# Graph layer: edge messages, windowed scatter sum, MLP, two normalizations

A Trainium2 kernel in raw Bass, and a series of changes to it. Each change is traced through the code, then its result is given.

Edges are taken in slots of four 128-edge tiles, ten slots an iteration. In each slot the Tensor queue forms the edge term with `linear`, the Vector queue adds gathered rows of `x` in `add_x`, the Scalar queue applies ReLU, and a one-hot matmul sums the messages into a 64-column window that `add_window` adds to `accT`. In the slots named by `SORTED`, outside the first and last iterations, two of the four tiles are not gathered by DMA; `pick`, `keep_rows`, `join` and `take` build them from `x3`, three bf16 parts of `x`, with selection matrices that `select` writes. Each step's `pick` stands two slots ahead of the slot that `STEPS` lists it under (`LEAD = 2`). Semaphore counts such as `s_pre`, `s_msg`, `s_st1`, `s_rows`, `s_join` and `s_took` order the queues, and the MLP and the normalizations follow.

## The inputs

The reference program's inputs, by name, type and shape:

~~~text
x: float32 [6250, 128]
src: int32 [200000]
dst: int32 [200000]
edge_attr_64: float32 [200000, 64]
L0_gnn_We: float32 [64, 128]
L0_gnn_be: float32 [128]
L0_gnn_W1: float32 [128, 128]
L0_gnn_b1: float32 [128]
L0_gnn_W2: float32 [128, 128]
L0_gnn_b2: float32 [128]
L0_gnn_gamma: float32 [128]
L0_gnn_beta: float32 [128]
L0_gnn_eps: float32 []
~~~

## The kernel

This version passes the check below. Parts that the changes do not touch are left out, as marked.

~~~python
import concourse.bass as bass
from concourse import mybir
from contextlib import ExitStack
def gine_layer_kernel(
    nc: bass.Bass,
    x: bass.AP,
    xt: bass.AP,
    src_loop: bass.AP,
    src_row: bass.AP,
    src_col: bass.AP,
    dst_tiles: bass.AP,
    dst_last: bass.AP,
    eat: bass.AP,
    we: bass.AP,
    be: bass.AP,
    w1: bass.AP,
    b1: bass.AP,
    w2: bass.AP,
    b2: bass.AP,
    gamma: bass.AP,
    beta: bass.AP,
    eps: bass.AP,
    out: bass.AP,
):
# ... lines 25 to 27 left out
    f16 = mybir.dt.float16
    ALU = mybir.AluOpType
    ACT = mybir.ActivationFunctionType
    AX = mybir.AxisListType
    P = 128
    N, HID = x.shape
    EDIM, E = eat.shape
    K = EDIM + 1
    EPS = 1e-5
    GROUP = 4
    WIN = 64
    SPAN = src_loop.shape[2] // GROUP
    PARTS = 2
    SLOTS = SPAN * PARTS
    TILES = SPAN * GROUP
    ITERS = src_loop.shape[0] // PARTS
    FULL = E // P
    REST = E - FULL * P
    GE = GROUP * P
    LOOPED = ITERS * SLOTS
    LASTT = FULL - LOOPED * GROUP
    GROUPS = LOOPED + 1
    LASTG = LOOPED
    assert 0 <= LASTT < GROUP and REST > 0
    NBLK = -(-N // P)
    BANKW = 512
    GBLK = -(-GROUPS // P)
    START = 1
    PIECE = -(-NBLK // 4)
    PIECES = [(b, min(PIECE, NBLK - b)) for b in range(0, NBLK, PIECE)]
    NQ = len(PIECES)
    SORTED = (4, 9)
    STEPS = (((0,), (1,)), ((2,), ()), ((3,), (4,)), ((5,), ()), ((6,), ()),
             ((7,), (8,)), ((9,), ()), ((10,), (11,)), ((12,), ()), ((13,), ()))
    NS = len(SORTED)
    HALF = 2
    EDGES = HALF * P
    CAP = 32
    NPAIR = -(-NBLK // 2)
    PAIRS = 4
    NTILE = -(-NPAIR // PAIRS)
    ROTATE = 2
    LEAD = 2
    NSTEP = NS * NTILE
    FIRST = tuple(q for k in range(NS) for q in range(SLOTS) if k * NTILE in STEPS[q][0])
    GAP = tuple((FIRST[k] - FIRST[k - 1]) % SLOTS for k in range(NS))
    LOWT = 3
    LOWP = LOWT * PAIRS
    assert len(FIRST) == NS and (NPAIR - LOWP) * CAP <= 416
    FAR = 8192.0
    AHEAD = 1
    CH = 484
    EARLY = 12
    EARLY_N = EARLY * CH
    TAIL = (N - EARLY_N) // 4 * 2
    CHUNKS = [(c * CH, CH) for c in range(EARLY)] + [(EARLY_N, TAIL), (EARLY_N + TAIL, N - EARLY_N - TAIL)]
    BATCHES = [(0, 4), (4, 8), (12, 8), (20, 8), (28, 8), (36, 8), (44, 5)]
    BY_ACT = 4
    assert BATCHES[-1][0] + BATCHES[-1][1] == NBLK and N < FAR and EDGES <= 2 * P
    BANK = BANKW
    WALL = -(-N // BANK)
    SPLIT = [(0, 7), (7, WALL)]
    ctx = ExitStack()
    with ctx:
        def sb(name, shape, dt=fp32):
            return ctx.enter_context(nc.sbuf_tensor(name, shape, dt))
        def sem(name):
            return ctx.enter_context(nc.semaphore(name))
# ... lines 96 to 157 left out
        SEL1 = NPAIR * 2 * CAP
        SEL2 = NTILE * EDGES
        spare = iota_all[:, :].bitcast(bf16)
        SETS = [(halves, 4096), (halves, 4096 + SEL1 + SEL2), (spare, 4800)][0:NS]
        sel1 = [m[:, a:a + SEL1].rearrange("p (b u r) -> p b u r", u=2, r=CAP) for m, a in SETS]
        sel2 = [m[:, a + SEL1:a + SEL1 + SEL2].rearrange("p (t e) -> p t e", t=NTILE) for m, a in SETS]
        assert 4096 + 2 * (SEL1 + SEL2) <= 2 * N and 4 * BANK + NTILE * 3 * HID <= 4800
        rows3 = iota_all[:, 2 * BANK:2 * BANK + NTILE * 3 * HID // 2].bitcast(bf16)\
            .rearrange("p (t a h) -> p t a h", t=NTILE, a=3)
        g_idx = sb("g_idx", [P, 1], i32)
        g_ea = sb("g_ea", [K, P])
# ... lines 169 to 172 left out
        ps = ctx.enter_context(nc.psum_tensor("ps", [P, 8, BANK], fp32))
# ... lines 174 to 179 left out
        def low_of_pairs(a, b):
            return ps[:, 4, 0:(b - a) * CAP]
        def ps_lin(k):
            return ps[:, k, :].rearrange("p (t n) -> p t n", t=GROUP)
        def ps_win():
            return ps[:, 2, 0:WIN]
        def ps_rows(p):
            return ps[:, (3, 7)[p % ROTATE], 0:3 * HID]
        s_xrow = sem("s_xrow")
        s_part = [sem("s_hi"), sem("s_mid")]
        s_rest = [sem("s_rest"), sem("s_least")]
        s_src = sem("s_src")
        s_own = sem("s_own")
# ... lines 193 to 207 left out
        s_const = sem("s_const")
        s_apart = sem("s_apart")
        s_small = sem("s_small")
        s_dst = sem("s_dst")
# ... lines 212 to 243 left out
        s_lift = sem("s_lift")
        s_zt = sem("s_zt")
        s_stat = sem("s_stat")
        s_var = sem("s_var")
        s_lsd = sem("s_lsd")
        s_inv = sem("s_inv")
        s_shift = sem("s_shift")
        s_y = [sem(f"s_y{n}") for n in range(len(BATCHES))]
        s_out = sem("s_out")
        block = ctx.enter_context(nc.Block())
        def wait_apart(eng, semaphore, value):
            eng.wait_ge(semaphore, value)
            eng.sem_inc(s_apart, 1)
        LAST = [(j, P) for j in range(LASTT)] + [(LASTT, REST)]
        LAST_E0 = LASTG * GE
        def spans(i):
            return not isinstance(i, int) or START <= i < ITERS - AHEAD
        def special(i, g):
            return g in SORTED and spans(i)
        def batch(j, k):
            return (j - START) * NS + k
        def at_step(j, p):
            return (j - START) * NSTEP + p
        def frame(i, g, x):
            q = g + LEAD + x
            return (i, q) if q < SLOTS else (i + 1, q - SLOTS)
        def starting(i, g, x):
            j, q = frame(i, g, x)
            return [(j, k) for k in range(NS) if FIRST[k] == q and spans(j)]
        def steps(i, g, x, part):
            j, q = frame(i, g, x)
            return [(j, p, (j, p - 1) if p else (j - 1, NSTEP - 1)) for p in STEPS[q][part]]
        def gathered(i, g):
            if special(i, g):
                return i * (16 * (GROUP - HALF)) + 16 * (GROUP - HALF + HALF * START)
            if g in SORTED and i >= START:
                return (i + 1) * (16 * GROUP) - 16 * HALF * (ITERS - AHEAD - START)
            return (i + 1) * (16 * GROUP)
        def before(i, g):
            if isinstance(i, int):
                return gathered(i - 1, g)
            if special(i, g):
                return i * (16 * (GROUP - HALF)) + 16 * HALF * START
            return i * (16 * GROUP)
        def run(eng, iteration):
            for i in range(START + 1):
                iteration(i)
            with eng.Fori(START + 1, ITERS - AHEAD - 1) as i:
                iteration(i)
            for i in range(ITERS - AHEAD - 1, ITERS):
                iteration(i)
        def flags_at(i, g):
            return isinstance(i, int) and i == ITERS - 1 and g == 5
        def flags(eng):
            eng.wait_ge(s_flag, 2)
            return (eng.value_load(flag[0:1, 0:1], min_val=0, max_val=1),
                    eng.value_load(flag[0:1, 1:2], min_val=0, max_val=1))
        def early(i, g):
            if not isinstance(i, int) or i < ITERS - AHEAD:
                return []
            at = (i - (ITERS - AHEAD)) * SLOTS + g
            return [c for c in range(EARLY) if c * (AHEAD * SLOTS) // EARLY == at]
        LATE = (ITERS - AHEAD) * SLOTS - 2
        def bank1(c):
            return 4 if c < EARLY else 4 + c % 2
        def bank2(c):
            return 5 if c < EARLY else 6 + c % 2
        def shared(n):
            return (0, 0, 4, 0, 4, 4, 1)[n]
        def zt(b, rows):
            return ps[0:rows, b // 4 % 8, b % 4 * P:(b % 4 + 1) * P]
        @block.sync
        def _(sp):
            def load_idx(i, h):
                sp.dma_start(idxb[h][:, :], src_loop[PARTS * i + h]).then_inc(s_idx[h], 16)
            def load_ea(i, h):
                sp.dma_start(ea[h][0:EDIM, :], eat[:, bass.ds((PARTS * i + h) * (TILES * P), TILES * P)])\
                  .then_inc(s_ea[h], 16)
# ... lines 322 to 332 left out
            def iteration(i):
                if isinstance(i, int) and i == 0:
                    return
                for h in range(PARTS):
                    for g in range(h * SPAN, (h + 1) * SPAN):
                        wait_apart(sp, s_xg[g], before(i, g))
                    load_idx(i, h)
                    wait_apart(sp, s_lin, (i - 1) * SLOTS + (h + 1) * SPAN)
                    load_ea(i, h)
            run(sp, iteration)
            sp.wait_ge(s_lin, (ITERS - 1) * SLOTS + SPAN)
            sp.dma_start(ea[0][0:EDIM, 0:E - LAST_E0], eat[:, LAST_E0:E]).then_inc(s_ea[0], 16)
            sp.wait_ge(s_flag, 1)
            general = sp.value_load(flag[0:1, 0:1], min_val=0, max_val=1)
            with sp.If(general > 0):
                def tile(t, r, n):
                    wait_apart(sp, g_sum, n * len(SPLIT))
                    sp.dma_start(g_idx[0:r, :], src_col[bass.ds(t * P, r), :]).then_inc(g_load, 16)
                    sp.dma_start(g_ea[0:EDIM, 0:r], eat[:, bass.ds(t * P, r)]).then_inc(g_load, 16)
                sp.dma_start(g_idx[0:P, :], src_col[0:P, :]).then_inc(g_load, 16)
                sp.dma_start(g_ea[0:EDIM, 0:P], eat[:, 0:P]).then_inc(g_load, 16)
                with sp.Fori(1, FULL) as t:
                    tile(t, P, t)
                tile(FULL, REST, FULL)
            for n, (b0, nb) in enumerate(BATCHES):
                sp.wait_ge(s_y[n], 1 + (shared(n) > 0))
                whole = nb if (b0 + nb) * P <= N else nb - 1
                sp.dma_start(out[b0 * P:(b0 + whole) * P, :].rearrange("(b p) h -> p b h", p=P),
                             y[:, b0:b0 + whole, :]).then_inc(s_out, 16)
                if whole < nb:
                    rows = N - (b0 + whole) * P
                    sp.dma_start(out[(b0 + whole) * P:N, :], y[0:rows, b0 + whole, :]).then_inc(s_out, 16)
            sp.wait_ge(s_out, 16 * (len(BATCHES) + (N % P > 0)))
        @block.gpsimd
        def _(pool):
            pool.memset(ident[:, :], 0.0).then_inc(s_const, 1)
            pool.iota(iota_i[:, :], pattern=[[1, P]], base=0, channel_multiplier=0).then_inc(s_const, 1)
            pool.iota(node[:, :], pattern=[[P, NBLK]], base=0, channel_multiplier=1).then_inc(s_const, 1)
            pool.wait_ge(s_const, 3)
            pool.affine_select(out=ident[:, :], in_=ident[:, :], compare_op=ALU.not_equal, fill=1.0,
                               base=0, pattern=[[-1, P]], channel_multiplier=1).then_inc(s_const, 1)
            def gather(slot, j, rows, index, done):
                pool.indirect_dma_start(
                    out=xg[0:rows, slot, j, :], out_offset=None, in_=x,
                    in_offset=bass.IndirectOffsetOnAxis(ap=index, axis=0)).then_inc(done, 16)
            def iteration(i):
                for g in range(SLOTS):
                    h, at = divmod(g * GROUP, TILES)
                    if at == 0:
                        wait_apart(pool, s_idx[h], (i + 1) * 16)
                    if not isinstance(i, int) or i:
                        wait_apart(pool, s_pre, (i - 1) * SLOTS + g + 1)
                    for j in range(GROUP - HALF * special(i, g)):
                        gather(g, j, P, idxb[h][:, at + j:at + j + 1], s_xg[g])
            run(pool, iteration)
            pool.wait_ge(s_last, 16 * len(LAST))
            pool.wait_ge(s_pre, (ITERS - 1) * SLOTS + 1)
            for j, r in LAST:
                gather(0, j, r, idx_last[0:r, j:j + 1], s_xg[0])
            pool.wait_ge(s_flag, 1)
            general = pool.value_load(flag[0:1, 0:1], min_val=0, max_val=1)
            with pool.If(general > 0):
                pool.wait_ge(s_h2[0], EARLY)
                pool.iota(iota_all[:, 0:N].bitcast(i32), pattern=[[1, N]], base=0, channel_multiplier=0)\
                    .then_inc(g_const, 1)
                def tile(r, n):
                    wait_apart(pool, g_load, (n + 1) * 32)
                    pool.indirect_dma_start(
                        out=g_xg[0:r, :], out_offset=None, in_=x,
                        in_offset=bass.IndirectOffsetOnAxis(ap=g_idx[0:r, :], axis=0)).then_inc(g_gat, 16)
                with pool.Fori(0, FULL) as t:
                    tile(P, t)
                tile(REST, FULL)
            pool.wait_ge(s_bn, 2)
            for n in range(BY_ACT, len(BATCHES)):
                b0, nb = BATCHES[n]
                a, b = b0 * P, min(N, (b0 + nb) * P)
                pool.tensor_scalar(accT[:, a:b], h2[:, a:b], bn_scale, bn_shift, ALU.mult, ALU.add)\
                    .then_inc(s_lift, 1)
                pool.wait_ge(s_lift, n - BY_ACT + 1)
                pool.tensor_scalar_max(accT[:, a:b], accT[:, a:b], 0.0).then_inc(s_relu[1], 1)
        @block.scalar
        def _(act):
# ... lines 416 to 434 left out
            def hidden(c, z):
                act.wait_ge(s_m1[z], c + 1)
                if c >= 2:
                    act.wait_ge(s_m2[z], c - 1)
                w = CHUNKS[c][1]
                act.activation(h1[:, c % 2, 0:w], ps[:, bank1(c), 0:w], ACT.Relu, bias=b1s).then_inc(s_h1[z], 1)
            def second(c, z):
                act.wait_ge(s_m2[z], c + 1)
                c0, w = CHUNKS[c]
                act.activation(h2[:, c0:c0 + w], ps[:, bank2(c), 0:w], ACT.Identity, bias=b2s)\
                   .then_inc(s_h2[z], 1)
            def part(q, which):
                if which:
                    act.wait_ge(s_rest[0], q + 1)
                else:
                    act.wait_ge(s_xrow, 32)
                a, b = PIECES[q][0], sum(PIECES[q])
                act.activation(x3[:, a:b, which, :], xrow[:, a:b, :], ACT.Copy).then_inc(s_part[which], 1)
            def keep_slots(j, k):
                b = batch(j, k)
                act.wait_ge(s_slot, b + 1)
                if not isinstance(b, int) or b:
                    act.wait_ge(s_sel2, 2 * b)
                act.activation(slotS[:, :], slot_at, ACT.Copy).then_inc(s_slotS, 1)
            def keep_rows(j, p):
                t, n = p % NTILE, at_step(j, p)
                act.wait_ge(s_st1, n + 1)
                if not isinstance(n, int) or n >= NTILE:
                    act.wait_ge(s_join, n - NTILE + 1)
                r = min(P, (NPAIR - t * PAIRS) * CAP)
                act.activation(rows3[0:r, t, :, :].rearrange("p a h -> p (a h)"), ps_rows(p)[0:r, :], ACT.Copy)\
                   .then_inc(s_rows, 1)
            def take(j, p):
                act.wait_ge(s_join, at_step(j, p) + 1)
                act.activation(xg[:, SORTED[p // NTILE], GROUP - HALF:GROUP, :], found, ACT.Copy).then_inc(s_took, 1)
            def keep(i, g, x, part):
                for j, p, (jb, pb) in steps(i, g, x, part):
                    if spans(j):
                        keep_rows(j, p)
                    if p % NTILE == 0 and spans(jb):
                        take(jb, pb)
            held = []
            def iteration(i):
                for g in range(SLOTS):
                    n = i * SLOTS + g
                    k = g % 2
                    act.wait_ge(s_pre, n + 1)
                    act.activation(msg[:, k, :, :], msg[:, k, :, :], ACT.Relu).then_inc(s_msg, 1)
                    if isinstance(i, int) and i == START - 1 and g < 2 * NQ:
                        part(g // 2, g % 2)
                    keep(i, g, 1, 1)
                    for j, b in starting(i, g, 4):
                        keep_slots(j, b)
                    keep(i, g, 2, 0)
                    for c in early(i, g):
                        if c == 0:
                            act.wait_ge(s_small, 16 * 6)
                        hidden(c, 0)
                        if c:
                            second(c - 1, 0)
                    if flags_at(i, g):
                        held.extend(flags(act))
            run(act, iteration)
            general, redo = held
            second(EARLY - 1, 0)
            act.wait_ge(s_pre, LASTG + 1)
            k = LASTG % 2
            act.activation(msg[:, k, 0:LASTT, :], msg[:, k, 0:LASTT, :], ACT.Relu).then_inc(s_msg, 1)
            act.activation(msg[0:REST, k, LASTT, :], msg[0:REST, k, LASTT, :], ACT.Relu).then_inc(s_msg, 1)
            with act.If(redo > 0):
                act.wait_ge(s_st, EARLY)
                for c in range(EARLY):
                    hidden(c, 1)
                    second(c, 1)
            for c in range(EARLY, len(CHUNKS)):
                hidden(c, 0)
                if c > EARLY:
                    second(c - 1, 0)
            second(len(CHUNKS) - 1, 0)
            act.wait_ge(s_bn, 1)
            act.activation(bn_sd, bn_var, ACT.Sqrt, bias=epsc[:, 0:1]).then_inc(s_sd, 1)
            act.wait_ge(s_bn, 2)
            def normed(n):
                b0, nb = BATCHES[n]
                a, b = b0 * P, min(N, (b0 + nb) * P)
                act.activation(accT[:, a:b], h2[:, a:b], ACT.Relu, scale=bn_scale, bias=bn_shift)\
                   .then_inc(s_relu[0], 1)
            def deviation(n):
                b0, nb = BATCHES[n]
                act.wait_ge(s_var, n + 1)
                act.activation(ln[:, DEV, b0:b0 + nb], ln[:, VAR, b0:b0 + nb], ACT.Sqrt, bias=epsc[:, 0:1],
                               scale=1.0 / HID).then_inc(s_lsd, 1)
# ... lines 527 to 542 left out
        def _(dve):
            done = [0]
            def step(ins):
                done[0] += 1
                ins.then_inc(s_pro, 1)
                dve.wait_ge(s_pro, done[0])
# ... lines 549 to 590 left out
            def excess():
                step(dve.tensor_reduce(over[:, 0:1], rel[:, 0:FULL], AX.X, ALU.max))
                step(dve.tensor_tensor(over[0:REST, 0:1], over[0:REST, 0:1], rel[0:REST, FULL:FULL + 1], ALU.max))
                dve.nop().then_inc(s_tr, 1)
            def settle():
                dve.wait_ge(s_tr, 7)
                step(dve.tensor_reduce(overT[0:1, 0:1], ps[0:1, 7, 0:P], AX.X, ALU.max))
                step(dve.tensor_scalar(flagf[0:1, 0:1], overT[0:1, 0:1], float(WIN), None, ALU.is_ge))
                dve.tensor_copy(flag[0:1, 0:1], flagf[0:1, 0:1]).then_inc(s_flag, 1)
                step(dve.tensor_reduce(flagf[0:1, 1:2], base[0:1, LATE:GROUPS], AX.X, ALU.min))
                step(dve.tensor_scalar(flagf[0:1, 2:3], flagf[0:1, 1:2], float(EARLY_N), None, ALU.is_lt))
                step(dve.tensor_tensor(flagf[0:1, 3:4], flagf[0:1, 2:3], flagf[0:1, 0:1], ALU.max))
                dve.tensor_copy(flag[0:1, 1:2], flagf[0:1, 3:4]).then_inc(s_flag, 1)
            def constants():
                dve.wait_ge(s_const, 4)
                dve.tensor_tensor(tri[:, :], iota_i[:, :], node[:, 0:1].to_broadcast([P, P]), ALU.is_gt)
                dve.tensor_copy(identh[:, :], ident[:, :])
                dve.memset(onesb[:, :], 1.0)
                dve.tensor_scalar(starts[:, :], iota[:, 0:NPAIR], float(CAP), None, ALU.mult)
                dve.tensor_copy(nodeu[:, :, :], nodes[:, 0:2].unsqueeze(2).to_broadcast([P, 2, CAP]))
            def split_sources():
                dve.wait_ge(s_src, 16)
                step(dve.tensor_scalar(part_all, src_all, 0x7fffff00, 3, ALU.bitwise_and, ALU.logical_shift_right))
                step(dve.tensor_copy(start_of, part_all))
                step(dve.tensor_scalar(part_all, src_all, 255, None, ALU.bitwise_and))
                step(dve.tensor_copy(low_of, part_all))
            dve.nop().then_inc(s_tr, 1)
            def one_hot(n, k, first):
                if not first:
                    dve.wait_ge(s_win, n - 1)
                t0 = n * GROUP
                dve.tensor_tensor(
                    hot[:, k, :, :],
                    rel[:, bass.ds(t0, GROUP)].unsqueeze(2).to_broadcast([P, GROUP, WIN]),
                    iota.unsqueeze(1).to_broadcast([P, GROUP, WIN]), ALU.is_equal).then_inc(s_hot, 1)
            def add_x(i, g, n, first):
                dve.wait_ge(s_lin, n + 1)
                dve.wait_ge(s_xg[g], gathered(i, g))
                if special(i, g):
                    dve.wait_ge(s_took, batch(i, SORTED.index(g)) + 1)
                dve.tensor_tensor(msg[:, g % 2, :, :], ps_lin(g % 2), xg[:, g, :, :], ALU.add).then_inc(s_pre, 1)
            def first_tile(j, k):
                return (j * SLOTS + SORTED[k]) * GROUP + (GROUP - HALF)
            def pairs_of(j, k):
                t0 = first_tile(j, k)
                b = batch(j, k)
                if not isinstance(b, int) or b:
                    dve.wait_ge(s_slot, b)
                dve.tensor_tensor(oh[:, :, :], start_of[:, bass.ds(t0, HALF)].unsqueeze(2).to_broadcast([P, HALF, NPAIR]),
                                  starts[:, :].unsqueeze(1).to_broadcast([P, HALF, NPAIR]), ALU.is_equal)\
                   .then_inc(s_oh, 1)
# ... lines 642 to 660 left out
            def spread_lows(j, k):
                b = batch(j, k)
                dve.wait_ge(s_slot, b + 1)
                dve.wait_ge(s_slotS, b + 1)
                if not isinstance(b, int) or b:
                    dve.wait_ge(s_low, 2 * b)
                dve.tensor_tensor(lows[:, :, :], low_at.unsqueeze(1).to_broadcast([NPAIR, NPAIR, CAP]),
                                  ident[0:NPAIR, 0:NPAIR].unsqueeze(2).to_broadcast([NPAIR, NPAIR, CAP]), ALU.mult)\
                   .then_inc(s_lows, 1)
            def select(j, k, part):
                b = batch(j, k)
                p0, p1 = ((0, LOWP), (LOWP, NPAIR))[part]
                t0, t1 = ((0, LOWT), (LOWT, NTILE))[part]
                if not isinstance(j, int) or j > START:
                    dve.wait_ge(s_join, at_step(j - 1, k * NTILE + t1 - 1) + 1)
                dve.wait_ge(s_low, 2 * b + part + 1)
                dve.tensor_tensor(sel1[k][:, p0:p1, :, :],
                                  low_of_pairs(p0, p1).rearrange("p (b r) -> p b r", r=CAP).unsqueeze(2)
# ... lines 679 to 685 left out
            def remains(q, which):
                a, b = PIECES[q][0], sum(PIECES[q])
                dve.wait_ge(s_part[which], q + 1)
                to = xrow[:, a:b, :] if which == 0 else x3[:, a:b, 2, :]
                dve.tensor_tensor(to, xrow[:, a:b, :], x3[:, a:b, which, :], ALU.subtract)\
                   .then_inc(s_rest[which], 1)
            def add_window(n, first=False, at=None):
                if at is None:
                    at = dve.value_load(basei[0:1, bass.ds(n, 1)], min_val=0, max_val=N - 1)
                dve.wait_ge(s_win, n + 1)
                if not first:
                    dve.wait_ge(s_acc, n)
                dve.tensor_tensor(accT[:, bass.ds(at, WIN)], accT[:, bass.ds(at, WIN)], ps_win(), ALU.add)\
                   .then_inc(s_acc, 1)
            held = []
            def add_before(n, g, first, at):
                if not first or g >= 2:
                    if first and g == 2:
                        dve.wait_ge(s_init, 2)
                    add_window(n - 2, first and g == 2, at)
            def iteration(i):
                first = isinstance(i, int) and i == 0
                skip = 2 if first else 0
                _, base_of = nc.values_load_multi_w_load_instructions(
                    basei[0:1, bass.ds(i * SLOTS - 2 + skip, SLOTS - skip)], engines=[mybir.EngineType.DVE],
                    min_val=0, max_val=N - 1,
                    skip_runtime_bounds_check_because="each is the least dst of a group, a row of out")
                for g in range(SLOTS):
                    n = i * SLOTS + g
                    if special(i, g):
                        dve.wait_ge(s_rel, batch(i, SORTED.index(g)) + 1)
                    one_hot(n, g % 2, first and g < 2)
                    closing = isinstance(i, int) and i == ITERS - 1
                    if not closing:
                        add_before(n, g, first, base_of[g - skip] if g >= skip else None)
                    for j, b in starting(i, g, 0):
                        select(j, b, 1)
                    for j, b in starting(i, g, 3):
                        ranks(j, b)
                    for j, b in starting(i, g, 2):
                        spread_lows(j, b)
                    for j, b in starting(i, g, 4):
                        pairs_of(j, b)
                    for j, b in starting(i, g, 1):
                        select(j, b, 0)
                    add_x(i, g, n, first and g < 2)
                    if closing:
                        for c in early(i, g):
                            dve.wait_ge(s_m1[0], c + 1)
                        add_before(n, g, first, base_of[g - skip])
                    if isinstance(i, int) and i == START - 1:
                        if g == 0:
                            constants()
                        if g == 6:
                            dve.wait_ge(s_rest[1], 2)
                            dve.memset(rows3[:, NTILE - 1, :, :], 0.0).then_inc(s_clear, 1)
                        if g == 1:
                            split_sources()
                        if g % 2 == 0 and g < 2 * NQ:
                            remains(g // 2, 0)
                        if g % 2 and g >= 3:
                            remains((g - 3) // 2, 1)
                    for c in early(i, g):
                        if c >= 2:
                            stats(c - 2, 0)
                    if isinstance(i, int) and i == ITERS - 1:
                        if g == 0:
                            excess()
                        if g == 3:
                            settle()
                    if flags_at(i, g):
                        held.extend(flags(dve))
            def stats(c, z):
                c0, w = CHUNKS[c]
                dve.wait_ge(s_h2[z], c + 1)
                dve.bn_stats(bnst[:, c, :], h2[:, c0:c0 + w]).then_inc(s_st, 1)
            run(dve, iteration)
            general, redo = held
            n, k = LASTG, LASTG % 2
            dve.wait_ge(s_win, n - 1)
            for j, r in LAST:
                last = dve.tensor_scalar(hot[0:r, k, j, :], iota[0:r, :], rel[0:r, LOOPED * GROUP + j:LOOPED * GROUP + j + 1],
                                         None, ALU.is_equal)
            last.then_inc(s_hot, 1)
            dve.wait_ge(s_lin, n + 1)
            dve.wait_ge(s_xg[0], gathered(ITERS - 1, 0) + 16 * len(LAST))
# ... lines 772 to 779 left out
            with dve.If(general > 0):
# ... lines 781 to 785 left out
                STEPS = 10
                def tile(t, g, r, n):
                    def wait(k):
                        dve.wait_ge(g_vec, n * STEPS + k)
                    dve.tensor_scalar(g_dst[0:r, 0:1], rel[0:r, bass.ds(t, 1)], float(WIN), None, ALU.is_ge)\
                       .then_inc(g_vec, 1)
# ... lines 792 to 810 left out
                    for m, (a, b) in enumerate(SPLIT):
                        dve.wait_ge(g_sum, n * len(SPLIT) + m + 1)
                        c0, c1 = a * BANK, min(N, b * BANK)
                        dve.tensor_tensor(accT[:, c0:c1], accT[:, c0:c1],
                                          ps[:, 0:b - a, :].rearrange("p a n -> p (a n)")[:, 0:c1 - c0], ALU.add)\
                           .then_inc(g_vec, 1)
                    wait(STEPS)
                with dve.Fori(0, LOOPED) as g:
                    for j in range(GROUP):
# ... lines 820 to 832 left out
            def stat(ins):
                done[0] += 1
                ins.then_inc(s_st, 1)
                dve.wait_ge(s_st, done[0])
# ... lines 837 to 881 left out
        def _(pe):
# ... lines 883 to 895 left out
            def linear(h, at, k, tiles):
                for j, r in tiles:
                    last = pe.matmul(ps_lin(k)[0:r, j, :], ea[h][:, (at + j) * P:(at + j) * P + r], wea[:, :],
                                     start=True, stop=True)
                last.then_inc(s_lin, 1)
            def window(k, tiles):
                for j, r in tiles:
                    last = pe.matmul(ps_win(), msg[0:r, k, j, :], hot[0:r, k, j, :],
                                     start=(j == 0), stop=(j == len(tiles) - 1))
                last.then_inc(s_win, 1)
            ALL = [(j, P) for j in range(GROUP)]
            def window_of(n, k, first):
                pe.wait_ge(s_msg, n + 1)
                pe.wait_ge(s_hot, n + 1)
                if not first:
                    pe.wait_ge(s_acc, n)
                window(k, ALL)
            def count(j, k):
                b = batch(j, k)
                pe.wait_ge(s_oh, b + 1)
                if not isinstance(b, int) or b:
                    pe.wait_ge(s_sel1, 2 * b - (GAP[k] < 4))
                pe.matmul(cum[:, 0, :], tri[:, :], oh[:, 0, :], start=True, stop=True)
                pe.matmul(cum[:, 1, :], onesb[:, :], oh[:, 0, :], start=True, stop=False)
                pe.matmul(cum[:, 1, :], tri[:, :], oh[:, 1, :], start=False, stop=True).then_inc(s_cum, 1)
            def place(j, k):
                b = batch(j, k)
                pe.wait_ge(s_rank, b + 1)
                if not isinstance(b, int) or b:
                    pe.wait_ge(s_sel1, 2 * b)
                for t in range(HALF):
                    pe.matmul(slot_at[:, t * P:(t + 1) * P], slot[:, t:t + 1].to_broadcast([P, P]), identh[:, :],
                              start=True, stop=True)
                for t in range(HALF):
                    last = pe.matmul(low_at, ohlow[:, t, :], rk[:, t, :], start=(t == 0), stop=(t == HALF - 1))
                last.then_inc(s_slot, 1)
            def share_lows(j, k, part):
                b = batch(j, k)
                if part:
                    pe.wait_ge(s_sel1, 2 * b + 1)
                else:
                    pe.wait_ge(s_lows, b + 1)
                p0, p1 = ((0, LOWP), (LOWP, NPAIR))[part]
                pe.matmul(low_of_pairs(p0, p1), onesb[0:NPAIR, :], lows[:, p0:p1, :].rearrange("p b r -> p (b r)"),
                          start=True, stop=True).then_inc(s_low, 1)
            def pick(j, p):
                (k, t), n = divmod(p, NTILE), at_step(j, p)
                if t in (0, LOWT):
                    pe.wait_ge(s_sel1, 2 * batch(j, k) + 1 + (t > 0))
                if isinstance(j, int) and j == START:
                    pe.wait_ge(s_rest[1], min(NQ, max(2, -(-2 * PAIRS * (t + 1) // PIECE))))
                if not isinstance(n, int) or n >= ROTATE:
                    pe.wait_ge(s_rows, n if p == 0 and NSTEP % ROTATE else n - ROTATE + 1)
                for u in range(2):
                    for c in range(PAIRS):
                        b = t * PAIRS + c
                        if 2 * b + u < NBLK:
                            last = pe.matmul(ps_rows(p)[c * CAP:(c + 1) * CAP, :], sel1[k][:, b, u, :],
                                             x3[:, 2 * b + u, :, :].rearrange("p a h -> p (a h)"),
                                             start=(u == 0), stop=(u == 1 or 2 * b + 1 >= NBLK))
                last.then_inc(s_st1, 1)
            def join(j, p):
                (k, t), n = divmod(p, NTILE), at_step(j, p)
                b = batch(j, k)
                pe.wait_ge(s_rows, n + 1)
                if t in (0, LOWT):
                    pe.wait_ge(s_sel2, 2 * b + 1 + (t > 0))
                if t == 0:
                    pe.wait_ge(s_clear, 1)
                    if not isinstance(b, int) or b:
                        pe.wait_ge(s_took, b)
                for e in range(HALF):
                    for a in range(3):
                        last = pe.matmul(found[:, e, :], sel2[k][:, t, e * P:(e + 1) * P], rows3[:, t, a, :],
                                         start=(t == 0 and e == 0 and a == 0),
                                         stop=(t == NTILE - 1 and e == HALF - 1 and a == 2))
                last.then_inc(s_join, 1)
            def gather(i, g, part):
                for j, p, (jb, pb) in steps(i, g, 0, part):
                    if spans(j):
                        pick(j, p)
                    if spans(jb):
                        join(jb, pb)
            held = []
            def iteration(i):
                first = isinstance(i, int) and i == 0
                for g in range(SLOTS):
                    n = i * SLOTS + g
                    h, at = divmod(g * GROUP, TILES)
                    if at == 0:
                        pe.wait_ge(s_ea[h], (i + 1) * 16)
                    if not first or g >= 2:
                        pe.wait_ge(s_pre, n - 1)
                    linear(h, at, g % 2, ALL)
                    gather(i, g, 0)
                    for c in early(i, g):
                        if c == 0:
                            pe.wait_ge(s_small, 16 * 6)
                        pe.wait_ge(s_acc, n - 2)
                        first_product(c, 0)
                        if c:
                            second_product(c - 1, 0)
                    if not first or g >= 1:
                        window_of(n - 1, (g - 1) % 2, first and g < 2)
                    gather(i, g, 1)
                    for j, k in starting(i, g, 4):
                        count(j, k)
                    for j, k in starting(i, g, 1):
                        share_lows(j, k, 1)
                    for j, k in starting(i, g, 3):
                        place(j, k)
                    for j, k in starting(i, g, 2):
                        share_lows(j, k, 0)
                    if isinstance(i, int) and i == ITERS - 1 and g == 1:
                        pe.wait_ge(s_tr, 6)
                        pe.transpose(ps[0:1, 7, 0:P], over[:, 0:1], ident[:, :]).then_inc(s_tr, 1)
                    if flags_at(i, g):
                        held.extend(flags(pe))
            def first_product(c, z):
                c0, w = CHUNKS[c]
                if c:
                    pe.wait_ge(s_h1[z], min(c, EARLY))
                pe.matmul(ps[:, bank1(c), 0:w], w1s[:, :], accT[:, c0:c0 + w], start=True, stop=True)\
                  .then_inc(s_m1[z], 1)
            def second_product(c, z):
                w = CHUNKS[c][1]
                pe.wait_ge(s_h1[z], c + 1)
                if c:
                    pe.wait_ge(s_h2[z], min(c, EARLY))
                pe.matmul(ps[:, bank2(c), 0:w], w2s[:, :], h1[:, c % 2, 0:w], start=True, stop=True)\
                  .then_inc(s_m2[z], 1)
# ... lines 1027 to 1037 left out
            with pe.If(general > 0):
                pe.wait_ge(g_const, 3)
                pe.wait_ge(s_h2[0], EARLY)
                STEPS = 10
                def tile(r, n, first):
                    pe.wait_ge(g_load, (n + 1) * 32)
                    if not first:
                        pe.wait_ge(g_vec, n * STEPS)
                    pe.matmul(ps[0:r, 7, 0:HID], g_ea[:, 0:r], wea[:, :], start=True, stop=True).then_inc(g_lin, 1)
                    pe.wait_ge(g_vec, n * STEPS + 8)
                    for m, (a, b) in enumerate(SPLIT):
                        if m:
                            pe.wait_ge(g_vec, n * STEPS + 8 + m)
                        for q in range(a, b):
                            w = min(BANK, N - q * BANK)
# ... lines 1053 to 1058 left out
                tile(REST, FULL, False)
                pe.wait_ge(g_vec, (FULL + 1) * STEPS)
            with pe.If(redo > 0):
                pe.wait_ge(s_acc, GROUPS)
# ... lines 1063 to 1073 left out
            def rows(n, second):
                b0, nb = BATCHES[n]
                for b in range(b0, b0 + nb):
                    r = min(P, N - b * P)
                    of = accT if second else xT
                    last = pe.matmul(zt(b, r), of[:, b * P:b * P + r], ident[:, :], is_transpose=True,
                                     start=not second and b % 4 == 0,
                                     stop=second and (b % 4 == 3 or b == NBLK - 1))
                return last
            def x_rows(n):
                b0, nb = BATCHES[n]
                for m, (c0, cb) in enumerate(BATCHES):
                    if (c0 + cb - 1) // 4 >= b0 // 4 - 8 and c0 // 4 <= (b0 + nb - 1) // 4 - 8:
                        pe.wait_ge(s_y[m], 1 + (shared(m) > 0))
                rows(n, False)
# ... lines 1089 to 1093 left out
            for n in range(len(BATCHES)):
                if n < BY_ACT:
                    pe.wait_ge(s_relu[0], n + 1)
                else:
                    pe.wait_ge(s_relu[1], n - BY_ACT + 1)
                rows(n, True).then_inc(s_zt, 1)
                if 4 <= n + 1 < len(BATCHES):
                    x_rows(n + 1)
def kernel(**inputs):
# ... lines 1103 to 1106 left out
    P, TILES, PARTS = 128, 20, 2
    a = {k: _np.asarray(v) for k, v in inputs.items()}
    x, src, dst, ea = a["x"], a["src"], a["dst"], a["edge_attr_64"]
    E = src.shape[0]
    full = E // P
    spans = full // (PARTS * TILES) * PARTS
    col = lambda v: v.reshape(-1, 1)
    data = {
        "x": x,
        "xt": x.T,
        "src_loop": src[:spans * TILES * P].reshape(spans, TILES, P).transpose(0, 2, 1),
        "src_row": src.reshape(1, -1),
        "src_col": col(src),
# ... lines 1120 to 1134 left out
    for name, v in data.items():
        v = _np.ascontiguousarray(v)
        arrays[f"in_{name}"] = v
        args.append(nc.dram_tensor(f"in_{name}", v.shape, _mybir.dt.from_np(v.dtype), kind="ExternalInput").ap())
    args.append(nc.dram_tensor("out", x.shape, _mybir.dt.float32, kind="ExternalOutput").ap())
# ... lines 1140 to 1143 left out
~~~

## The check

Each version is built for the chip and then run in the instruction-level simulator with its race detector on. The run must end, and the outputs must be finite and agree with the reference within bounds. A version can fail by a data race (a PSUM bank conflict among them), a semaphore race, a deadlock, NaN or inf, wrong values, a read of memory that it has not written, or a refusal by the build. The simulator fills memory that was never written with NaN and refuses most reads of bytes that still belong to an earlier tile.

## Change 1, to the kernel above

~~~diff
--- before.py
+++ after.py
@@ -272,7 +272,7 @@
             return [(j, k) for k in range(NS) if FIRST[k] == q and spans(j)]
         def steps(i, g, x, part):
             j, q = frame(i, g, x)
-            return [(j, p, (j, p - 1) if p else (j - 1, NSTEP - 1)) for p in STEPS[q][part]]
+            return [(j, p) for p in STEPS[q][part] if spans(j)]
         def gathered(i, g):
             if special(i, g):
                 return i * (16 * (GROUP - HALF)) + 16 * (GROUP - HALF + HALF * START)
@@ -372,6 +372,8 @@
             pool.affine_select(out=ident[:, :], in_=ident[:, :], compare_op=ALU.not_equal, fill=1.0,
                                base=0, pattern=[[-1, P]], channel_multiplier=1).then_inc(s_const, 1)
             def gather(slot, j, rows, index, done):
+                for _ in range(8):
+                    pool.sem_inc(s_apart, 1)
                 pool.indirect_dma_start(
                     out=xg[0:rows, slot, j, :], out_offset=None, in_=x,
                     in_offset=bass.IndirectOffsetOnAxis(ap=index, axis=0)).then_inc(done, 16)
@@ -467,25 +469,26 @@
             def take(j, p):
                 act.wait_ge(s_join, at_step(j, p) + 1)
                 act.activation(xg[:, SORTED[p // NTILE], GROUP - HALF:GROUP, :], found, ACT.Copy).then_inc(s_took, 1)
-            def keep(i, g, x, part):
-                for j, p, (jb, pb) in steps(i, g, x, part):
-                    if spans(j):
+            def keep(i, g):
+                for part in range(2):
+                    for j, p in steps(i, g, 0, part):
                         keep_rows(j, p)
-                    if p % NTILE == 0 and spans(jb):
-                        take(jb, pb)
+                for part in range(2):
+                    for j, p in steps(i, g, -1, part):
+                        if p % NTILE == NTILE - 1:
+                            take(j, p)
             held = []
             def iteration(i):
                 for g in range(SLOTS):
                     n = i * SLOTS + g
                     k = g % 2
+                    keep(i, g)
                     act.wait_ge(s_pre, n + 1)
                     act.activation(msg[:, k, :, :], msg[:, k, :, :], ACT.Relu).then_inc(s_msg, 1)
                     if isinstance(i, int) and i == START - 1 and g < 2 * NQ:
                         part(g // 2, g % 2)
-                    keep(i, g, 1, 1)
-                    for j, b in starting(i, g, 4):
+                    for j, b in starting(i, g, 3):
                         keep_slots(j, b)
-                    keep(i, g, 2, 0)
                     for c in early(i, g):
                         if c == 0:
                             act.wait_ge(s_small, 16 * 6)
@@ -971,11 +974,12 @@
                                          stop=(t == NTILE - 1 and e == HALF - 1 and a == 2))
                 last.then_inc(s_join, 1)
             def gather(i, g, part):
-                for j, p, (jb, pb) in steps(i, g, 0, part):
-                    if spans(j):
-                        pick(j, p)
-                    if spans(jb):
-                        join(jb, pb)
+                for j, p in steps(i, g, 0, part):
+                    pick(j, p)
+                if part == 0:
+                    for was in range(2):
+                        for j, p in steps(i, g, -1, was):
+                            join(j, p)
             held = []
             def iteration(i):
                 first = isinstance(i, int) and i == 0
~~~

The change makes `join` and `take` run one slot after their step's `pick`, moves `keep` ahead of each slot's ReLU and `keep_slots` one slot later, and adds eight `s_apart` increments before every gather. Two things are to be checked: whether the waits on `s_st1`, `s_rows`, `s_join` and `s_took` form no cycle, and whether each `take` reaches `xg` between its previous reader and its own `add_x`.

With `SORTED = (4, 9)` no slot holds more than two of the 14 steps. In slot n the Tensor queue issues `linear`, the part-0 `pick`, the `join`s of slot n-1's steps, window n-1, then the part-1 `pick`. `pick` of step s waits for the copy of step s-2, made in an earlier slot. The Scalar queue copies both parts before its wait for `s_pre` at n+1. The part-1 pick stands behind window n-1, whose `s_msg` count came from ReLU n-1, already past. `join` needs slot n-1's copies, `take` needs this slot's `join`, and a tile-0 `join` needs the previous slot's `take`. Every wait points to an earlier slot or line, so no circle forms.

Steps 6 and 13 stand in `STEPS[4]` and `STEPS[9]`, so their `take`s come at g = 3 and g = 8. The Scalar queue has by then passed `s_pre` for slots 2 and 7 of that iteration, beyond the previous iteration's `add_x` of slots 4 and 9. The new `add_x` waits for `s_took`, and special gathers write only tiles 0 and 1.

Verdict: it passes the check.

Result: the version passed the check.

## Change 2, on top of change 1

~~~diff
--- before.py
+++ after.py
@@ -56,9 +56,9 @@
     PIECE = -(-NBLK // 4)
     PIECES = [(b, min(PIECE, NBLK - b)) for b in range(0, NBLK, PIECE)]
     NQ = len(PIECES)
-    SORTED = (4, 9)
-    STEPS = (((0,), (1,)), ((2,), ()), ((3,), (4,)), ((5,), ()), ((6,), ()),
-             ((7,), (8,)), ((9,), ()), ((10,), (11,)), ((12,), ()), ((13,), ()))
+    SORTED = (3, 6, 9)
+    STEPS = (((0, 1), ()), ((2, 3), ()), ((4, 5), ()), ((6, 7), ()), ((8, 9), ()), ((10, 11), ()),
+             ((12, 13), ()), ((14, 15), ()), ((16, 17), ()), ((18, 19), (20,)))
     NS = len(SORTED)
     HALF = 2
     EDGES = HALF * P
@@ -372,8 +372,6 @@
             pool.affine_select(out=ident[:, :], in_=ident[:, :], compare_op=ALU.not_equal, fill=1.0,
                                base=0, pattern=[[-1, P]], channel_multiplier=1).then_inc(s_const, 1)
             def gather(slot, j, rows, index, done):
-                for _ in range(8):
-                    pool.sem_inc(s_apart, 1)
                 pool.indirect_dma_start(
                     out=xg[0:rows, slot, j, :], out_offset=None, in_=x,
                     in_offset=bass.IndirectOffsetOnAxis(ap=index, axis=0)).then_inc(done, 16)
~~~

The change sorts three slots per iteration instead of two, lays twenty-one steps out about two per slot, and drops the eight `s_apart` increments before each gather. Two things are to be checked: whether `pick`, `keep_rows`, `join` and `take` can all proceed with two steps in a slot, and whether the third set in `spare` and the shared `slotS` are free when rewritten.

`STEPS` holds two steps per part 0 and step 20 in a part 1. `pick` waits for the copy two steps back, made one slot earlier, or for step 20 in the same slot, where the Scalar queue copies step 18 after ReLU n-1 and the part-0 picks; step 0 waits for all copies, because steps 20 and 0 share bank 3. The tightest slot joins steps 6 and 7: `join` of 7 waits for `take` of 6. The Scalar queue reaches that `take` after copying steps 8 and 9, whose picks stand ahead of both joins, and it needs only `join` of 6. All four proceed. The takes fall at g = 2, 5 and 8, ahead of `add_x` in 3, 6 and 9.

The third set covers bf16 columns 4800 to 8191 of `spare`; `rows3` ends at 4736. Its first `select`, iteration 1 slot 4, waits for `s_low` from Tensor slot 3. In slot 0 that queue waited in `pick` for `s_rest[1]` at 4, so every `remains` is over. Later rewrites wait for the previous iteration's `s_join`. `keep_slots` rewrites `slotS` only after `s_sel2` reaches 2b, two counts for each earlier batch.

Verdict: it passes the check.

Result: the version passed the check.

## Change 3, to the kernel above

~~~diff
--- before.py
+++ after.py
@@ -737,7 +737,6 @@
                         if g == 0:
                             constants()
                         if g == 6:
-                            dve.wait_ge(s_rest[1], 2)
                             dve.memset(rows3[:, NTILE - 1, :, :], 0.0).then_inc(s_clear, 1)
                         if g == 1:
                             split_sources()
~~~

The change removes the Vector queue's wait for `s_rest[1]` to reach 2 before the memset of the last tile of `rows3`. Two things are to be checked: whether every earlier access to the bytes under that tile, those of `remains` included, is ordered before the memset without that wait, and whether `s_clear` still orders the memset before `keep_rows` and `join` use the tile.

`rows3` starts at word 1024 of `iota_all` with 192 words a tile, so its last tile covers words 2176 to 2367. The removed count of 2 stood for `remains(0, 1)` and `remains(1, 1)`. The latter is issued in slot 5 of iteration 0 and reads `xrow[:, 13:26, :]`, 13 blocks of 128 words. The definition of `xrow` is left out, but the removed wait and the floor of 2 under the `s_rest[1]` count in `pick` imply that it shares `iota_all` with `rows3`; counted from word 0 these blocks cover words 1664 to 3327, which include the tile. The memset is issued in slot 6.

Between them the Vector queue waits for `s_win` at 5, `s_acc` at 4, `s_slot` and `s_slotS` at 1, `s_lin` at 7 and `s_xg[6]` at 64. `remains(1, 1)` raises only `s_rest[1]`, and the Tensor queue first waits for that in `pick`, slot 8. No wait carries its completion, so the memset races with that read. The Trainium skill's page "VectorE: DVE Perf Modes" finds one intervening operation enough against the stale reads it measured; four stand here, but that page measured reads after writes, not this write after a read, and the detector wants a semaphore.

`s_clear` holds: `join` of step 0 waits for it, `pick` of step 6 follows on that queue, and `keep_rows` waits for that pick.

Verdict: it fails with a data race.

Result: the version failed with a data race.

~~~text
RaceCondition: Single-core race (core 0)
WRITE(iota_all) without proper synchronization with prior op READ(iota_all) which is DVE instruction #68, but this WRITE is only synchronized with DVE instructions through #65.
Prior Instruction I-1787 : DVE TensorTensor wait:S[s_mid]>=2 out=[dt.bfloat16@x3_set+5248:[[18816, 128], [384, 13], [1, 128]]] in=[dt.float32@iota_all_set+1664:[[6272, 128], [1, 1664]], dt.bfloat16@x3_set+5120:[[18816, 128], [384, 13], [1, 128]]] op=AluOpType.subtract  update:S[s_least]++1
Current Instruction I-1803 : DVE Memset out=[dt.uint32@iota_all_set+2176:[[6272, 128], [1, 192]]] mode=Const constant=0  update:S[s_clear]++1
~~~

## Change 4, to the kernel above

~~~diff
--- before.py
+++ after.py
@@ -56,9 +56,9 @@
     PIECE = -(-NBLK // 4)
     PIECES = [(b, min(PIECE, NBLK - b)) for b in range(0, NBLK, PIECE)]
     NQ = len(PIECES)
-    SORTED = (4, 9)
-    STEPS = (((0,), (1,)), ((2,), ()), ((3,), (4,)), ((5,), ()), ((6,), ()),
-             ((7,), (8,)), ((9,), ()), ((10,), (11,)), ((12,), ()), ((13,), ()))
+    SORTED = (3, 6, 9)
+    STEPS = (((0,), (1,)), ((2,), (3,)), ((4,), (5, 6)), ((7,), (8,)), ((9,), (10,)), ((11,), (12, 13)),
+             ((14,), (15,)), ((16,), (17,)), ((18,), (19,)), ((20,), ()))
     NS = len(SORTED)
     HALF = 2
     EDGES = HALF * P
~~~

The change sorts three slots per iteration, 3, 6 and 9, instead of two, and spreads twenty-one steps over both parts of the ten slots. Two things are to be checked: whether `count`, `place` and `keep_slots` meet no circular wait or early overwrite with batches three slots apart, and whether the third set in `spare` overlaps no bytes still in use.

`FIRST` is (0, 3, 6) and `GAP` is (4, 3, 3). Let a batch's first `pick` stand in slot m, so its `select` parts stand in Vector slots m-1 and m. Three slots apart, the next batch's `count` stands in Tensor slot m-1 and waits for `s_sel1` at 2b-1, the first part. That part needs `share_lows` of slot m-2. The second `share_lows` is issued behind `count`, so no share is unread while `count` writes. `place`, in slot m, waits for 2b. `keep_slots` follows ReLU m-1 and the part-1 copies of slot m; it needs `place` and `s_sel2` at 2b. Of the Scalar queue, window m-1 needs only ReLU m-1, and the second `select` precedes `add_x` of slot m, so no circle forms. With gap 4, `count` waits for 2b.

The third set covers bf16 columns 4800 to 8191; `rows3` ends at 4736. Its first `select`, iteration 1 slot 3, waits for `s_low` from Tensor slot 2. In slot 0 step 4 made that queue wait for `s_rest[1]` at 4, so every `remains` had ended.

Verdict: it passes the check.

Result: the version passed the check.
